# A change to a kernel

A Trainium2 kernel in Tile for eight cores. Each change is traced through the code before it is run; then its result is given, and at the end why.

## The inputs

From the reference program:

~~~python
kernel_name = 'mk_vit_tower_d1_tok_img768_r4_b78b77'
~~~

The reference program's inputs, by name, type and shape, before any split over the cores:

~~~text
x: bfloat16 [64, 12, 224, 224]
L0_tok_channel_weights: bfloat16 [12, 192]
L0_attn_Wqkv_w: bfloat16 [192, 576]
L0_attn_Wqkv_b: bfloat16 [576]
L0_attn_sel_w: bfloat16 [192, 2]
L0_attn_sel_b: bfloat16 [2]
L0_attn_out_w: bfloat16 [192, 192]
L0_attn_out_b: bfloat16 [192]
L0_attn_temperature: bfloat16 [1]
L0_ffn_in_weight: bfloat16 [768, 192]
L0_ffn_in_bias: bfloat16 [768]
L0_ffn_out_weight: bfloat16 [768, 192]
~~~

## The kernel

This version passes the check below.

~~~python
import ml_dtypes
import numpy as np
import concourse.bass as bass
from concourse import mybir
from concourse.replica_groups import get_cc_xor_peer_info
BF = mybir.dt.bfloat16
F32 = mybir.dt.float32
U32 = mybir.dt.uint32
AF = mybir.ActivationFunctionType
OP = mybir.AluOpType
AX = mybir.AxisListType
PSUM = bass.MemoryType.PSUM
GROUPS = (2, 2, 2, 2)
NB = 8
E = 192
HID = 768
NT = 196
NH = 12
TOP = 14
EPS = 1e-5
NEG = -3.0e38
def input_shard_spec():
    return {"x": (("core_a", "core_b", "hbm"), None, None, None)}
class Consts:
    def __init__(self, np_dtype, rows):
        self.parts, self.at, self.width, self.np_dtype, self.rows = [], {}, 0, np_dtype, rows
    def add(self, name, a):
        a = np.asarray(a, np.float32)
        full = np.zeros((self.rows, a.shape[1]), np.float32)
        full[: a.shape[0]] = a
        self.at[name] = (self.width, a.shape)
        self.parts.append(full)
        self.width += a.shape[1]
    def load(self, nc, pool, dt, name, eng):
        arr = np.concatenate(self.parts, 1).astype(self.np_dtype)
        dram = nc.inline_tensor(arr)
        self.tile = pool.tile([self.rows, self.width], dt, name=name)
        eng.dma_start(out=self.tile[:], in_=dram[:, :])
    def __getitem__(self, name):
        o, (p, w) = self.at[name]
        return self.tile[:p, o:o + w]
def make_consts():
    bf = ml_dtypes.bfloat16
    cb = Consts(bf, 128)
    cb.add("S1", np.arange(112)[:, None] // 8 == np.arange(14)[None, :])
    ind = np.zeros((128, 14))
    for j in range(14):
        lo = j * 16 if j < 7 else 16 + (j - 7) * 16
        ind[lo:lo + 16, j] = 1
    cb.add("ind", ind)
    cb.add("mask7", np.arange(84)[:, None] // 12 == np.arange(7)[None, :])
    hm = np.arange(96)[:, None] // 16 == np.arange(6)[None, :]
    cb.add("hmq", 0.25 * hm)
    cb.add("hm12", np.concatenate([np.arange(96)[:, None] // 16 + 6 * a == np.arange(12)[None, :] for a in range(2)], 1))
    cb.add("ident", np.eye(128))
    cb.add("iota", np.tile(np.concatenate([np.arange(0, 196, 2), np.arange(1, 196, 2)])[None], (128, 1)))
    cs = Consts(bf, 13)
    cs.add("rep", np.arange(12)[:, None] == np.arange(84)[None, :] % 12)
    rh = np.zeros((13, 45))
    rl = np.zeros((13, 45))
    for c in range(12):
        rh[c, c] = rh[c, 12 + c] = 1
        rl[c, 32 + c] = 1
    rh[12, 24] = 1
    rl[12, 44] = 1
    cs.add("reph", rh)
    cs.add("repl", rl)
    p1 = np.zeros((12, 128))
    p2 = np.zeros((12, 128))
    for c in range(12):
        p1[c, 45 + c] = p1[c, 57 + c] = 1
        p2[c, c] = 1
    cs.add("place1", p1)
    cs.add("place2", p2)
    e = np.zeros((1, 128))
    e[0, 82] = 1
    cs.add("e82", e)
    e = np.zeros((1, 128))
    e[0, 12] = 1
    cs.add("e12", e)
    cs.add("ones", np.ones((8, 128)))
    cf = Consts(np.float32, 98)
    cf.add("identf", np.eye(98))
    cf.add("tok", 2 * np.arange(98)[:, None] + np.arange(2)[None, :])
    cf.add("bmask", np.eye(8))
    return cb, cs, cf
class Stream:
    def __init__(self, gen, prio, t):
        self.gen, self.prio, self.ready = gen, prio, t
        self.want = next(gen)
class Interleave:
    LAT = 0.2
    def __init__(self, pools):
        self.engine, self.events, self.streams, self.table = {}, {}, [], None
        self.free = {k: [(0.0, i) for i in range(n)] for k, n in pools.items()}
        self.released, self.signalled, self.now = [], [], 0.0
        self.streamed, self.filler = [], None
    def spawn(self, gen, prio):
        self.streams.append(Stream(gen, prio, self.now))
    def release(self, pool, idx):
        self.released.append((pool, idx))
    def signal(self, ev):
        self.signalled.append(ev)
    def start(self, s):
        eng, dur, o = s.want
        t = s.ready
        for ev in o.get("need", ()):
            if ev not in self.events:
                return None
            t = max(t, self.events[ev])
        t = max(t, o.get("at", 0.0))
        if "acq" in o:
            if not self.free[o["acq"]]:
                return None
            t = max(t, min(self.free[o["acq"]])[0])
        if eng:
            t = max(t, self.engine.get(eng, 0.0))
        tab = o.get("tab")
        if tab and tab != self.table:
            t += 1.3
        return t
    def keep_warm(self, until):
        t = max(self.engine.get("PE", 0.0), 8.0)
        n = 0
        while until - t > 0.3:
            seen = sum(c for a, c in self.streamed if a > t - 3.4)
            if seen < 4500:
                n += 1
                self.streamed.append((t, 512))
            t += 0.25
            self.engine["PE"] = t
        slots = [x for x in self.free["b"] if x[0] <= t]
        if n and slots:
            self.filler(min(slots)[1], n)
    def run(self):
        while self.streams:
            best = None
            for s in self.streams:
                t = self.start(s)
                if t is not None and (best is None or (t, s.prio) < best[:2]):
                    best = (t, s.prio, s)
            assert best, [(s.gen.__name__, s.want) for s in self.streams]
            t, _, s = best
            eng, dur, o = s.want
            if eng == "PE":
                self.keep_warm(t)
                self.streamed.append((t, getattr(dur, "cols", 0)))
            send = None
            if "acq" in o:
                slot = min(self.free[o["acq"]])
                self.free[o["acq"]].remove(slot)
                send = slot[1]
            if o.get("tab"):
                self.table = o["tab"]
            end = t + dur
            if eng:
                self.engine[eng] = end
            s.ready = self.now = end + (self.LAT if eng else 0.0)
            try:
                s.want = s.gen.send(send)
            except StopIteration:
                self.streams.remove(s)
            for pool, idx in self.released:
                self.free[pool].append((end + self.LAT, idx))
            for ev in self.signalled:
                self.events[ev] = end + self.LAT
            self.released, self.signalled = [], []
class Pass(float):
    cols = 0
def pe(n, cols):
    t = Pass(n * max(0.0265, cols / 2050.0))
    t.cols = n * cols
    return t
def dve(cols, n=1):
    return n * (0.07 + cols / 960.0)
def act(cols, n=1):
    return n * (0.055 + cols / 1200.0)
def pool_(cols, n=1):
    return n * (0.12 + cols / 600.0)
def kernel(tc, ins, outs):
    nc = tc.nc
    x, out = ins["x"], outs[0]
    cw_d, wqkv_d, bqkv_d = ins["L0_tok_channel_weights"], ins["L0_attn_Wqkv_w"], ins["L0_attn_Wqkv_b"]
    selw_d, selb_d, wo_d, bo_d = ins["L0_attn_sel_w"], ins["L0_attn_sel_b"], ins["L0_attn_out_w"], ins["L0_attn_out_b"]
    temp_d, w1_d, b1_d, w2_d = ins["L0_attn_temperature"], ins["L0_ffn_in_weight"], ins["L0_ffn_in_bias"], ins["L0_ffn_out_weight"]
    V, A, G, T = nc.vector, nc.scalar, nc.gpsimd, nc.tensor
    pid = nc.sync.partition_id()
    cb, cs, cf = make_consts()
    NG = len(GROUPS)
    bases = [sum(GROUPS[:i]) for i in range(NG)]
    XB = 4
    with tc.sbuf_pool(name="x", bufs=1) as xp, tc.sbuf_pool(name="w", bufs=1) as wp, \
            tc.tile_pool(name="ps", bufs=1, space=PSUM) as pp:
        def bank(i, shape, dt=F32):
            return pp.tile(shape, dt, name=f"b{i}")
        xv = x.rearrange("m c (p r) w -> p (m c) (r w)", r=2)
        xt = []
        def load_x(m):
            xt.append(xp.tile([112, 12, 448], BF, name=f"x{m % XB}"))
            nc.sync.dma_start(out=xt[m][:], in_=xv[:, m * 12:(m + 1) * 12, :])
        load_x(0)
        cw = wp.tile([12, E], BF, name="cw")
        nc.scalar.dma_start(out=cw[:], in_=cw_d[:, :])
        cb.load(nc, wp, BF, "cb", nc.scalar)
        cs.load(nc, wp, BF, "cs", nc.scalar)
        cf.load(nc, wp, F32, "cf", nc.scalar)
        selw = wp.tile([96, 2, 2], BF, name="selw")
        G.dma_start(out=selw[:], in_=selw_d.rearrange("(a p) t -> p a t", p=96))
        sc_b = wp.tile([128, 3], BF, name="sc_b")
        G.dma_start(out=sc_b[:, 0:2], in_=selb_d.rearrange("(o t) -> o t", o=1).broadcast_to([128, 2]))
        G.dma_start(out=sc_b[:, 2:3], in_=temp_d.rearrange("(o t) -> o t", o=1).broadcast_to([128, 1]))
        wqkv = wp.tile([96, 2, 576], BF, name="wqkv")
        w1 = wp.tile([128, 6, E], BF, name="w1")
        w2 = wp.tile([128, 6, E], BF, name="w2")
        wo = wp.tile([96, 2, E], BF, name="wo")
        nc.scalar.dma_start(out=w1[:], in_=w1_d.rearrange("(p a) f -> p a f", p=128))
        nc.scalar.dma_start(out=wqkv[:], in_=wqkv_d.rearrange("(a p) f -> p a f", p=96))
        nc.scalar.dma_start(out=w2[:], in_=w2_d.rearrange("(p a) f -> p a f", p=128))
        nc.scalar.dma_start(out=wo[:], in_=wo_d.rearrange("(a p) f -> p a f", p=96))
        b1 = wp.tile([128, 6], BF, name="b1")
        G.dma_start(out=b1[:], in_=b1_d.rearrange("(p a) -> p a", p=128))
        bqkv = wp.tile([96, 6], BF, name="bqkv")
        G.dma_start(out=bqkv[:], in_=bqkv_d.rearrange("(a p) -> p a", p=96))
        bo = wp.tile([1, E], BF, name="bo")
        G.dma_start(out=bo[:], in_=bo_d.rearrange("(o t) -> o t", o=1))
        for m in range(1, XB):
            load_x(m)
        h1s, Es, TTs, TCs, bds, CTs, lnTs = [], [], [], [], [], [], []
        for i in range(2):
            t = wp.tile([128, 2, 4, 128], BF, name=f"h1_{i}")
            G.memset(t[:, :, :, 84:128], 0.0)
            h1s.append(t)
        mhalf = wp.tile([128, 8], F32, name="mhalf")
        G.memset(mhalf[:], -0.5)
        for i, n in enumerate(GROUPS):
            t = wp.tile([84, n * 392 + 64], BF, name=f"E_{i}")
            G.memset(t[:, n * 392:], 0.0)
            Es.append(t)
            t = wp.tile([98, n, 2, 128], BF, name=f"TT_{i}")
            G.memset(t[:, :, :, 24:32], 0.0)
            G.memset(t[:, :, :, 83:128], 0.0)
            G.memset(t[:, :, :, 24:25], 1.0)
            G.memset(t[:, :, :, 44:45], 1.0)
            G.memset(t[:, :, :, 81:82], 1.0)
            TTs.append(t)
            t = wp.tile([98, n, 2, 4, 32], BF, name=f"TC_{i}")
            V.memset(t[:, :, :, :, 12:32], 0.0)
            V.memset(t[:, :, :, :, 12:13], 1.0)
            TCs.append(t)
            t = wp.tile([128, 3, n, 32], BF, name=f"CT_{i}")
            V.memset(t[:], 0.0)
            CTs.append(t)
            t = wp.tile([97, 2, n * 32], BF, name=f"lnT_{i}")
            V.memset(t[96:97, :, :], 1.0)
            lnTs.append(t)
            bds.append(wp.tile([n, n, 32], BF, name=f"bd_{i}"))
        rv = wp.tile([98, 8, NB, 2 * E], BF, name="rv")
        og = rv[:, 0].rearrange("p m (k e) -> p m k e", k=2)
        ov = out.rearrange("b (p k) e -> p b (k e)", k=2)
        il = Interleave({"b": 6, "po": 1, "h1": 2})
        spare = wp.tile([128, 640], BF, name="spare")
        V.memset(spare[:], 0.0)
        def filler(i, n):
            t = bank(i, [128, 512])
            for _ in range(n):
                T.matmul(out=t[:], lhsT=spare[:, 0:128], rhs=spare[:, 128:640], start=True, stop=True)
        il.filler = filler
        W = {}
        def channel_weights():
            cwm = wp.tile([12, 2], F32, name="cwm")
            yield "DVE", 1.0, dict(at=5.0)
            V.tensor_reduce(out=cwm[:, 0:1], in_=cw[:], axis=AX.X, op=OP.add)
            V.tensor_scalar(out=cwm[:, 1:2], in0=cwm[:, 0:1], scalar1=1.0 / E, scalar2=None, op0=OP.mult)
            cwcf = wp.tile([12, E], F32, name="cwcf")
            V.tensor_scalar(out=cwcf[:], in0=cw[:], scalar1=cwm[:, 1:2], scalar2=None, op0=OP.subtract)
            cwc = wp.tile([12, E], BF, name="cwc")
            V.tensor_copy(out=cwc[:], in_=cwcf[:])
            i = yield "PE", 0.2, dict(acq="b")
            pt = bank(i, [96, 2, 12])
            for a in range(2):
                T.transpose(out=pt[:, a, :], in_=cwcf[:, a * 96:(a + 1) * 96], identity=cf["identf"][:12, :12])
            yield "DVE", 0.8, dict(at=7.0)
            cTf = wp.tile([96, 2, 12], F32, name="cTf")
            V.tensor_copy(out=cTf[:], in_=pt[:])
            cT = wp.tile([96, 2, 2, 12], BF, name="cT")
            V.tensor_copy(out=cT[:, :, 0, :], in_=cTf[:])
            V.tensor_tensor(out=cT[:, :, 1, :], in0=cTf[:], in1=cT[:, :, 0, :], op=OP.subtract)
            dsel = wp.tile([96, 2], F32, name="dsel")
            V.tensor_tensor(out=dsel[:], in0=selw[:, :, 1], in1=selw[:, :, 0], op=OP.subtract)
            il.release("b", i)
            W.update(cwc=cwc, cT=cT)
            il.signal("cT")
            i = yield "PE", 0.4, dict(acq="b")
            pq = bank(i, [12, 16])
            for a in range(2):
                T.matmul(out=pq[:, 0:12], lhsT=cTf[:, a, :], rhs=cTf[:, a, :], start=a == 0, stop=a == 1)
            for a in range(2):
                T.matmul(out=pq[:, 12:13], lhsT=cTf[:, a, :], rhs=dsel[:, a:a + 1], start=a == 0, stop=a == 1)
            yield "DVE", 0.8, {}
            mq = wp.tile([12, 13], F32, name="mq")
            V.tensor_scalar(out=mq[:, 0:12], in0=pq[:, 0:12], scalar1=1.0 / E, scalar2=None, op0=OP.mult)
            V.tensor_copy(out=mq[:, 12:13], in_=pq[:, 12:13])
            w3s = wp.tile([12, 50], BF, name="w3s")
            V.memset(w3s[:, 25:37], 0.0)
            V.tensor_copy(out=w3s[:, 0:12], in_=cb["ident"][0:12, 0:12])
            V.tensor_copy(out=w3s[:, 12:25], in_=mq[:])
            V.tensor_tensor(out=w3s[:, 37:50], in0=mq[:], in1=w3s[:, 12:25], op=OP.subtract)
            il.release("b", i)
            i = yield "PE", 0.1, dict(acq="b")
            p3 = bank(i, [84, 50])
            T.matmul(out=p3[:], lhsT=cs["rep"], rhs=w3s[:], start=True, stop=True)
            yield "DVE", 0.6, {}
            w3 = wp.tile([84, 50], BF, name="w3")
            V.tensor_copy(out=w3[:], in_=p3[:])
            sc = wp.tile([128, 3], F32, name="sc")
            V.tensor_copy(out=sc[:, 2:3], in_=sc_b[:, 2:3])
            V.reciprocal(out=sc[:, 0:1], in_=sc[:, 2:3])
            V.tensor_tensor(out=sc[:, 2:3], in0=sc_b[:, 1:2], in1=sc_b[:, 0:1], op=OP.subtract)
            V.tensor_tensor(out=sc[:, 1:2], in0=sc[:, 2:3], in1=sc[:, 0:1], op=OP.mult)
            il.release("b", i)
            W.update(w3=w3, sc=sc)
            il.signal("w3")
        def setup():
            EX = wp.tile([128, 4, 6, TOP], BF, name="EX")
            W["EX"] = EX
            yield "Pool", 2.5, dict(at=6.0)
            G.tensor_scalar(out=EX[:], in0=cb["ident"].rearrange("p (m s) -> p m s", m=4)[:, :, :TOP].unsqueeze(2).to_broadcast([128, 4, 6, TOP]),
                            scalar1=-100.0, scalar2=None, op0=OP.mult)
            for i, n in enumerate(GROUPS):
                G.tensor_scalar(out=bds[i][:], in0=cf["bmask"][:n, :n].unsqueeze(2).to_broadcast([n, n, 32]), scalar1=-1.0, scalar2=None, op0=OP.mult)
            il.signal("EX")
        def ffn_weights():
            cTp = wp.tile([97, 2, 128], BF, name="cTp")
            w1b = wp.tile([128, 6, 97], BF, name="w1b")
            w1t = wp.tile([97, 2, HID], BF, name="w1t")
            wf1 = wp.tile([128, HID], BF, name="wf1")
            wres = wp.tile([128, 193], BF, name="wres")
            W.update(w1t=w1t, wf1=wf1, wres=wres)
            yield "DVE", 0.7, dict(need=["cT"], at=9.0)
            V.memset(cTp[:], 0.0)
            V.memset(cTp[96:97, 1, 81:82], 1.0)
            V.tensor_copy(out=cTp[:96, :, 69:81], in_=W["cT"][:, :, 0, :])
            V.tensor_copy(out=w1b[:, :, 0:96], in_=w1[:, :, 96:192])
            V.tensor_copy(out=w1b[:, :, 96], in_=b1[:])
            for a in range(2):
                i = yield "PE", 0.6, dict(acq="b")
                pw = bank(i, [96 + a, HID], BF)
                for c in range(6):
                    T.transpose(out=pw[:, c * 128:(c + 1) * 128], in_=w1b[:, c, :] if a else w1[:, c, 0:96], identity=cb["ident"])
                if a:
                    yield "DVE", 0.5, {}
                    V.tensor_copy(out=w1t[0:97, 1, :], in_=pw[:])
                else:
                    yield "Act", 0.7, {}
                    A.copy(out=w1t[0:96, 0, :], in_=pw[:])
                il.release("b", i)
            for s in range(2):
                i = yield "PE", 0.6, dict(acq="b")
                pw = bank(i, [128, 384])
                T.matmul(out=pw[:], lhsT=cTp[:96, 0, :], rhs=w1t[0:96, 0, s * 384:(s + 1) * 384], start=True, stop=False)
                T.matmul(out=pw[:], lhsT=cTp[:, 1, :], rhs=w1t[:, 1, s * 384:(s + 1) * 384], start=False, stop=True)
                yield "Act", 0.4, {}
                A.copy(out=wf1[:, s * 384:(s + 1) * 384], in_=pw[:])
                il.release("b", i)
            i = yield "PE", 0.4, dict(acq="b")
            pw = bank(i, [128, 193])
            T.matmul(out=pw[:, 0:E], lhsT=cs["place1"], rhs=cw[:], start=True, stop=False)
            T.matmul(out=pw[:, 0:E], lhsT=cs["place2"], rhs=W["cwc"][:], start=False, stop=True)
            T.matmul(out=pw[:, E:E + 1], lhsT=cs["e82"], rhs=cs["ones"][0:1, 0:1], start=True, stop=True)
            yield "DVE", 0.3, {}
            V.tensor_copy(out=wres[:], in_=pw[:])
            il.release("b", i)
            il.signal("wf1")
        def attention_weights():
            aq = wp.tile([96, 2, 13], F32, name="aq")
            ak = wp.tile([96, 2, 12], F32, name="ak")
            av = wp.tile([96, 2, 32], BF, name="av")
            akm = wp.tile([96, 2, 6, 12], F32, name="akm")
            avm = wp.tile([96, 2, 12, 32], BF, name="avm")
            gh = wp.tile([13, 2, 144], BF, name="gh")
            gbig = wp.tile([45, 12, 45], BF, name="gbig")
            fh = wp.tile([128, 3, E], BF, name="fh")
            W.update(gbig=gbig, fh=fh)
            yield "Pool", 0.8, dict(at=9.0)
            G.memset(av[:], 0.0)
            G.memset(gbig[:], 0.0)
            i = yield "PE", 1.5, dict(acq="b", need=["cT"], at=10.0)
            pa = bank(i, [96, 3, 2, 12])
            for q in range(3):
                for hc in range(2):
                    j = 0
                    for a in range(2):
                        for l in range(2):
                            T.matmul(out=pa[:, q, hc, :], lhsT=wqkv[:, a, q * E + hc * 96:q * E + hc * 96 + 96],
                                     rhs=W["cT"][:, a, l, :], start=j == 0, stop=j == 3)
                            j += 1
            yield "Act", 0.4, {}
            A.copy(out=aq[:, :, 0:12], in_=pa[:, 0])
            A.copy(out=ak[:], in_=pa[:, 1])
            A.copy(out=av[:, :, 0:12], in_=pa[:, 2])
            il.release("b", i)
            yield "Pool", 2.5, {}
            G.tensor_copy(out=aq[:, :, 12], in_=bqkv[:, 0:2])
            G.tensor_copy(out=av[:, :, 12], in_=bqkv[:, 4:6])
            for hc in range(2):
                G.tensor_tensor(out=akm[:, hc], in0=ak[:, hc, :].unsqueeze(1).to_broadcast([96, 6, 12]),
                                in1=cb["hmq"].unsqueeze(2).to_broadcast([96, 6, 12]), op=OP.mult)
            for hc in range(2):
                G.tensor_tensor(out=avm[:, hc], in0=av[:, hc, :].unsqueeze(1).to_broadcast([96, 12, 32]),
                                in1=cb["hm12"][:, hc * 12:hc * 12 + 12].unsqueeze(2).to_broadcast([96, 12, 32]), op=OP.mult)
            i = yield "PE", 0.5, dict(acq="b")
            pg = bank(i, [13, 144])
            for hc in range(2):
                T.matmul(out=pg[:, hc * 72:(hc + 1) * 72], lhsT=aq[:, hc, :], rhs=akm[:, hc], start=True, stop=True)
            yield "DVE", 0.5, {}
            V.tensor_copy(out=gh[:, 0], in_=pg[:])
            V.tensor_tensor(out=gh[:, 1], in0=pg[:], in1=gh[:, 0], op=OP.subtract)
            il.release("b", i)
            i = yield "PE", 0.3, dict(acq="b")
            pb = bank(i, [45, 12, 12])
            T.matmul(out=pb[:], lhsT=cs["reph"], rhs=gh[:, 0], start=True, stop=False)
            T.matmul(out=pb[:], lhsT=cs["repl"], rhs=gh[:, 1], start=False, stop=True)
            yield "Act", 0.5, {}
            A.copy(out=gbig[:, :, 0:12], in_=pb[:])
            A.copy(out=gbig[:, :, 12:24], in_=pb[:])
            A.copy(out=gbig[:, :, 32:44], in_=pb[:])
            il.release("b", i)
            il.signal("gbig")
            for t in range(3):
                i = yield "PE", 0.3, dict(acq="b")
                pw = bank(i, [128, E])
                for hc in range(2):
                    T.matmul(out=pw[:], lhsT=avm[:, hc, 4 * t:4 * t + 4, :], rhs=wo[:, hc, :], start=hc == 0, stop=hc == 1 and t > 0)
                if t == 0:
                    T.matmul(out=pw[:], lhsT=cs["e12"], rhs=bo[:], start=False, stop=True)
                yield "Act", 0.3, {}
                A.copy(out=fh[:, t, :], in_=pw[:])
                il.release("b", i)
            il.signal("fh")
        def pool_image(g, m, s):
            gm = bases[g] + m
            i = yield "PE", pe(48, 14), dict(acq="b", at=8.2 + 3.65 * gm if gm else 5.5)
            xm = xt[gm]
            p1 = bank(i, [128, 2, 14, 12])
            for c in range(12):
                for jh in range(2):
                    for r in range(2):
                        T.matmul(out=p1[:, jh, :, c], lhsT=xm[:, c, r * 224 + jh * 96:r * 224 + jh * 96 + 128],
                                 rhs=cb["S1"], start=r == 0, stop=r == 1)
            if gm + XB < NB:
                load_x(gm + XB)
            h = yield "Act", act(336), dict(acq="h1")
            hh = h1s[h]
            p1v = p1.rearrange("p a (b i) c -> p (a b) (i c)", b=2)
            A.copy(out=hh[:, 0, :, 0:84], in_=p1v)
            yield "DVE", dve(336), {}
            V.tensor_tensor(out=hh[:, 1, :, 0:84], in0=p1v, in1=hh[:, 0, :, 0:84], op=OP.subtract)
            il.release("b", i)
            if m == 0:
                s["p2i"] = yield "PE", pe(8, 7), dict(acq="b")
                s["p2"] = bank(s["p2i"], [128, s["n"], 2, 14])
                il.signal(("p2", g))
            else:
                yield "PE", pe(8, 7), dict(need=[("p2", g)])
            for ih in range(2):
                for jh in range(2):
                    for l in range(2):
                        T.matmul(out=s["p2"][:, m, ih, jh * 7:(jh + 1) * 7], lhsT=hh[:, l, jh * 2 + ih, :],
                                 rhs=cb["ind"][:, jh * 7:(jh + 1) * 7], start=l == 0, stop=l == 1)
            il.release("h1", h)
            il.signal(("pooled", g, m))
        def expand(g, s):
            n, Et = s["n"], Es[g]
            yield "Act", act(28 * n), dict(need=[("pooled", g, m) for m in range(n)])
            hi2 = wp.tile([84, n, 2, 14], BF, name=f"hi2_{g}")
            lo2 = wp.tile([84, n, 2, 14], BF, name=f"lo2_{g}")
            p2 = s["p2"]
            A.copy(out=hi2[:], in_=p2[:84])
            yield "DVE", dve(28 * n), {}
            V.tensor_tensor(out=lo2[:], in0=p2[:84], in1=hi2[:], op=OP.subtract)
            il.release("b", s["p2i"])
            Ev = Et[:, :n * 392].rearrange("p (m l i a j) -> p m l i a j", m=n, l=2, i=2, a=7)
            mk = cb["mask7"].unsqueeze(1).unsqueeze(3).to_broadcast([84, n, 7, 14])
            def half(eng, l, src, ih):
                eng.tensor_tensor(out=Ev[:, :, l, ih], in0=src[:, :, ih, :].unsqueeze(2).to_broadcast([84, n, 7, 14]), in1=mk, op=OP.mult)
            def low():
                yield "Pool", pool_(98 * n), {}
                half(G, 1, lo2, 0)
                yield "Pool", pool_(98 * n), {}
                half(G, 1, lo2, 1)
                il.signal(("Elo", g))
            il.spawn(low(), s["prio"])
            yield "DVE", dve(49 * n, 2), {}
            half(V, 0, hi2, 0)
            half(V, 0, hi2, 1)
            i = yield "PE", pe(6 * n, 25), dict(acq="b", need=[("Elo", g), "w3"])
            p3 = bank(i, [128, n, 2, 25])
            w3 = W["w3"]
            for m in range(n):
                for k in range(2):
                    hi = Et[:, bass.ds(m * 392 + k, 128, step=2)]
                    lo = Et[:, bass.ds(m * 392 + 196 + k, 128, step=2)]
                    T.matmul(out=p3[:, m, k, :], lhsT=hi, rhs=w3[:, 0:25], start=True, stop=False)
                    T.matmul(out=p3[:, m, k, :], lhsT=hi, rhs=w3[:, 25:50], start=False, stop=False)
                    T.matmul(out=p3[:, m, k, :], lhsT=lo, rhs=w3[:, 0:25], start=False, stop=True)
            yield "Act", act(50 * n), {}
            pk = wp.tile([98, n, 2, 25], F32, name=f"pk_{g}")
            A.copy(out=pk[:], in_=p3[:98])
            il.release("b", i)
            yield "DVE", dve(24 * n, 2) + 0.3, {}
            pr = wp.tile([98, n, 2, 12], F32, name=f"pr_{g}")
            V.tensor_tensor(out=pr[:], in0=pk[:, :, :, 0:12], in1=pk[:, :, :, 12:24], op=OP.mult)
            stt = wp.tile([98, 9, n, 2], F32, name=f"st_{g}")
            var, ve, rstd, s1, t1, t2, rr, r2, dd = [stt[:, i] for i in range(9)]
            V.tensor_reduce(out=var, in_=pr[:], axis=AX.X, op=OP.add)
            V.tensor_scalar(out=ve, in0=var, scalar1=EPS, scalar2=None, op0=OP.add)
            yield "Pool", 0.1 + 0.41 * n, {}
            mh = mhalf[:98, :2 * n].rearrange("p (a b) -> p a b", b=2)
            G.tensor_tensor(out=rstd, in0=ve, in1=mh, op=OP.pow)
            ddT = wp.tile([98, 2, n], F32, name=f"ddT_{g}")
            s.update(pk=pk, var=var, rstd=rstd, s1=s1, t2=t2, rr=rr, r2=r2, dd=dd, mh=mh, ddT=ddT)
            il.spawn(features(g, s), s["prio"])
            yield "DVE", 0.3, {}
            sc = W["sc"]
            V.tensor_tensor(out=t1, in0=pk[:, :, :, 24], in1=rstd, op=OP.mult)
            V.tensor_scalar(out=ddT.rearrange("p k n -> p n k"), in0=t1, scalar1=sc[:98, 0:1], scalar2=sc[:98, 1:2], op0=OP.mult, op1=OP.add)
            il.signal(("dd", g))
            i = yield "PE", 0.35, dict(acq="b")
            pd = bank(i, [n, 98, 2])
            for k in range(2):
                T.transpose(out=pd[:, :, k], in_=ddT[:, k, :], identity=cf["identf"])
            yield "DVE", 1.9, {}
            pdf = pd.rearrange("m p k -> m (p k)")
            v16 = wp.tile([n, 16], F32, name=f"v16_{g}")
            i16 = wp.tile([n, 16], U32, name=f"i16_{g}")
            dw_ = wp.tile([n, 196], F32, name=f"dw_{g}")
            V.max(out=v16[:, 0:8], in_=pdf)
            V.match_replace(out=dw_[:], in_to_replace=v16[:, 0:8], in_values=pdf, imm_value=NEG)
            V.max_index(out=i16[:, 0:8], in_max=v16[:, 0:8], in_values=pdf)
            V.max(out=v16[:, 8:16], in_=dw_[:])
            V.max_index(out=i16[:, 8:16], in_max=v16[:, 8:16], in_values=dw_[:])
            bd = bds[g]
            V.tensor_tensor(out=bd[:, :, 0:TOP], in0=i16[:, 0:TOP].unsqueeze(1).to_broadcast([n, n, TOP]),
                            in1=cf["bmask"][:n, :n].unsqueeze(2).to_broadcast([n, n, TOP]), op=OP.mult)
            il.release("b", i)
            R = s["R"]
            i = yield "PE", 0.2, dict(acq="b", need=["EX"])
            pi = bank(i, [128, R + 1])
            T.matmul(out=pi[:, 0:R], lhsT=cs["ones"][:n, :], rhs=bd[:], start=True, stop=True)
            T.matmul(out=pi[:R, R:R + 1], lhsT=bd[:], rhs=cs["ones"][:n, 0:1], start=True, stop=True)
            yield "DVE", dve(32 * n, 2) + 0.1, {}
            S = wp.tile([98, 2, n, 32], BF, name=f"S_{g}")
            for k in range(2):
                V.tensor_scalar(out=S[:, k], in0=pi[:98, 0:R].rearrange("p (m s) -> p m s", m=n), scalar1=cf["tok"][:, k:k + 1], scalar2=None, op0=OP.is_equal)
            ic = wp.tile([R, 1], F32, name=f"ic_{g}")
            V.tensor_copy(out=ic[:], in_=pi[:R, R:R + 1])
            il.release("b", i)
            s.update(S=S, ic=ic)
            il.signal(("S", g))
            il.spawn(masks(g, s), s["prio"])
            TT = TTs[g]
            i = yield "PE", pe(2 * n, 32), dict(acq="b", need=[("TT", g)])
            pt = bank(i, [128, n, 32])
            for m in range(n):
                for k in range(2):
                    T.matmul(out=pt[:, m, :], lhsT=TT[:, m, k, :], rhs=S[:, k, m, :], start=k == 0, stop=k == 1)
            il.signal(("gathered", g))
            yield "DVE", dve(32 * n), {}
            Ts = wp.tile([83, n, 32], BF, name=f"Ts_{g}")
            V.tensor_copy(out=Ts[:], in_=pt[:83])
            il.release("b", i)
            s["Ts"] = Ts
            il.signal(("Ts", g))
            for m0 in range(0, n, 2):
                il.spawn(attend(g, m0, min(2, n - m0), s), s["prio"])
            il.spawn(selected(g, s), s["prio"])
            i = yield "PE", 0.2, dict(acq="b", need=["wf1"])
            phs = bank(i, [R, 193])
            T.matmul(out=phs[:], lhsT=Ts[:], rhs=W["wres"][0:83], start=True, stop=True)
            yield "Act", act(193), {}
            hs = wp.tile([R, 193], F32, name=f"hs_{g}")
            A.copy(out=hs[:], in_=phs[:])
            il.release("b", i)
            s["hs"] = hs
            il.signal(("hs", g))
        def features(g, s):
            n, TT, TC = s["n"], TTs[g], TCs[g]
            pk, rstd, s1, t2, var, rr, r2, dd, mh = [s[k] for k in ("pk", "rstd", "s1", "t2", "var", "rr", "r2", "dd", "mh")]
            P_ = pk[:, :, :, 0:12]
            pn = wp.tile([98, n, 2, 12], F32, name=f"pn_{g}")
            f = lambda a, b: TT[:, :, :, a:b]
            yield "DVE", dve(24 * n) + 0.5, {}
            V.tensor_tensor(out=pn[:], in0=P_, in1=rstd.unsqueeze(3).to_broadcast([98, n, 2, 12]), op=OP.mult)
            V.tensor_scalar(out=s1, in0=rstd, scalar1=1.0, scalar2=None, op0=OP.add)
            V.tensor_tensor(out=t2, in0=s1, in1=var, op=OP.mult)
            V.tensor_tensor(out=t2, in0=t2, in1=s1, op=OP.mult)
            V.tensor_scalar(out=t2, in0=t2, scalar1=EPS, scalar2=None, op0=OP.add)
            def tanh():
                yield "Act", 0.1, dict(need=[("dd", g)])
                A.activation(out=dd, in_=s["ddT"].rearrange("p k n -> p n k"), func=AF.Tanh, scale=0.5)
                il.signal(("tanh", g))
            il.spawn(tanh(), s["prio"])
            yield "Pool", 0.1 + 0.41 * n + 0.4 + pool_(24 * n, 2), {}
            G.tensor_tensor(out=rr, in0=t2, in1=mh, op=OP.pow)
            G.tensor_tensor(out=r2, in0=rr, in1=s1, op=OP.mult)
            G.tensor_copy(out=f(45, 57), in_=P_)
            G.tensor_tensor(out=f(57, 69), in0=P_, in1=f(45, 57), op=OP.subtract)
            yield "Pool", pool_(24 * n, 4), {}
            G.tensor_copy(out=f(0, 12), in_=pn[:])
            G.tensor_copy(out=f(32, 44), in_=pn[:])
            G.tensor_tensor(out=f(12, 24), in0=pn[:], in1=f(0, 12), op=OP.subtract)
            G.tensor_tensor(out=f(69, 81), in0=P_, in1=r2.unsqueeze(3).to_broadcast([98, n, 2, 12]), op=OP.mult)
            yield "Pool", 0.15 + pool_(96 * n), dict(need=[("tanh", g)])
            G.tensor_scalar(out=f(82, 83), in0=dd.unsqueeze(3), scalar1=0.5, scalar2=0.5, op0=OP.mult, op1=OP.add)
            il.signal(("TT", g))
            G.tensor_copy(out=TC.rearrange("p n k b c -> p (n k) b c")[:, :, :, 0:12],
                          in_=pn.rearrange("p n k c -> p (n k) c").unsqueeze(2).to_broadcast([98, 2 * n, 4, 12]))
        def masks(g, s):
            n, R, S, ic, TT = s["n"], s["R"], s["S"], s["ic"], TTs[g]
            io = cb["iota"][:R, :].rearrange("p (k t) -> p k t", k=2)
            kp = wp.tile([98, n, 2], F32, name=f"kp_{g}")
            mb = wp.tile([R, 2, 98], BF, name=f"mb_{g}")
            ST = wp.tile([R, 2, 98], BF, name=f"ST_{g}")
            yield "DVE", dve(64 * n) + 0.3, {}
            V.tensor_reduce(out=kp.rearrange("p n k -> p k n"), in_=S[:], axis=AX.X, op=OP.add)
            V.tensor_scalar(out=kp[:], in0=kp[:], scalar1=-1.0, scalar2=1.0, op0=OP.mult, op1=OP.add)
            V.tensor_scalar(out=mb[:], in0=io, scalar1=ic[:], scalar2=100.0, op0=OP.is_gt, op1=OP.mult)
            s.update(mb=mb, ST=ST)
            il.signal(("mb", g))
            yield "Pool", pool_(74 * n), dict(need=[("gathered", g)])
            G.tensor_tensor(out=TT[:, :, :, 45:82], in0=TT[:, :, :, 45:82], in1=kp.unsqueeze(3).to_broadcast([98, n, 2, 37]), op=OP.mult)
            i = yield "PE", pe(2 * n, 98), dict(acq="b")
            pT = bank(i, [128, n, 2, 98], BF)
            for m in range(n):
                for k in range(2):
                    T.transpose(out=pT[:, m, k, :], in_=TT[:, m, k, :], identity=cb["ident"][:98, :98])
            yield "Act", act(196 * n), {}
            T2 = wp.tile([128, n, 2, 98], BF, name=f"T2_{g}")
            A.copy(out=T2[:], in_=pT[:])
            il.release("b", i)
            s["T2"] = T2
            il.signal(("T2", g))
            for m0 in range(0, n, 2):
                il.spawn(dense(g, m0, min(2, n - m0), s), s["prio"] + 50)
            yield "Pool", 0.75, {}
            G.tensor_scalar(out=ST[:], in0=io, scalar1=ic[:], scalar2=None, op0=OP.is_equal)
            il.signal(("ST", g))
        def attend(g, m0, nn, s):
            Ts, CT, TC = s["Ts"], CTs[g], TCs[g]
            i = yield "PE", pe(12, TOP * nn), dict(acq="b", need=["gbig"])
            pu = bank(i, [45, nn, 12, TOP])
            for h in range(NH):
                T.matmul(out=pu[:, :, h, :], lhsT=W["gbig"][:, h, :], rhs=Ts[0:45, m0:m0 + nn, 0:TOP], start=True, stop=True)
            U = wp.tile([45, nn, 12, TOP], BF, name=f"U_{g}_{m0}")
            yield "Act", act(168 * nn), {}
            A.copy(out=U[:], in_=pu[:])
            yield "DVE", dve(168 * nn), {}
            V.tensor_tensor(out=U[32:45], in0=pu[32:45], in1=U[32:45], op=OP.subtract)
            il.release("b", i)
            for a in range(nn):
                il.spawn(softmax(g, m0 + a, a, U, s), s["prio"])
            i = None
            for a in range(nn):
                if a == 0:
                    i = yield "PE", pe(2, 168), dict(need=[("at", g, m0 + a)], acq="b")
                    pc = bank(i, [128, nn, 168])
                else:
                    yield "PE", pe(2, 168), dict(need=[("at", g, m0 + a)])
                for k in range(2):
                    T.matmul(out=pc[:, a, :], lhsT=TC[:, m0 + a, k].rearrange("p b c -> p (b c)"), rhs=s["at", m0 + a][:, k, :], start=k == 0, stop=k == 1)
            pcv = pc.rearrange("p m (t b j) -> p b m t j", t=3, b=4)
            def part(b):
                o = CT[32 * b:32 * b + 13, :, m0:m0 + nn, 0:TOP].rearrange("p t m j -> p m t j")
                if b % 2:
                    A.copy(out=o, in_=pcv[32 * b:32 * b + 13, b])
                else:
                    V.tensor_copy(out=o, in_=pcv[32 * b:32 * b + 13, b])
            yield "DVE", dve(42 * nn, 2), {}
            for b in range(4):
                part(b)
            il.engine["Act"] = il.engine.get("Act", 0.0) + act(42 * nn, 2)
            il.release("b", i)
            il.signal(("CT", g, m0))
        def softmax(g, m, a, U, s):
            R = s["R"]
            i = yield "PE", pe(4, 196), dict(acq="b", need=[("mb", g), ("T2", g)])
            ps = bank(i, [84, 2, 196])
            for q in range(2):
                T.matmul(out=ps[:, q, :], lhsT=W["EX"][:R, m], rhs=s["mb"][:], start=True, stop=False)
                T.matmul(out=ps[:, q, :], lhsT=U[:, a, q * 6:(q + 1) * 6, :], rhs=s["T2"][0:45, m], start=False, stop=True)
            yield "DVE", dve(392), {}
            nm = wp.tile([84, 2], F32, name=f"nm_{g}_{m}")
            V.tensor_reduce(out=nm[:], in_=ps[:], axis=AX.X, op=OP.max, negate=True)
            yield "Act", act(196, 2) + 0.2, dict(tab="X")
            ex = wp.tile([84, 2, 196], BF, name=f"ex_{g}_{m}")
            sm = wp.tile([84, 2], F32, name=f"sm_{g}_{m}")
            for q in range(2):
                A.activation(out=ex[:, q, :], in_=ps[:, q, :], func=AF.Exp, bias=nm[:, q:q + 1], accum_out=sm[:, q:q + 1])
            il.release("b", i)
            yield "DVE", 0.5, {}
            V.reciprocal(out=sm[:], in_=sm[:])
            dg = wp.tile([84, 2, 84], BF, name=f"dg_{g}_{m}")
            for q in range(2):
                V.tensor_scalar(out=dg[:, q, :], in0=cb["ident"][:84, :84], scalar1=sm[:, q:q + 1], scalar2=None, op0=OP.mult)
            i = yield "PE", pe(4, 84), dict(acq="b")
            pe_ = bank(i, [98, 2, 168])
            for q in range(2):
                for k in range(2):
                    T.matmul(out=pe_[:, k, q * 84:(q + 1) * 84], lhsT=ex[:, q, k * 98:(k + 1) * 98], rhs=dg[:, q, :], start=True, stop=True)
            at = wp.tile([98, 2, 168], BF, name=f"at_{g}_{m}")
            if a % 2:
                yield "Act", act(336), {}
                A.copy(out=at[:], in_=pe_[:])
            else:
                yield "DVE", dve(336), {}
                V.tensor_copy(out=at[:], in_=pe_[:])
            il.release("b", i)
            s["at", m] = at
            il.signal(("at", g, m))
        def selected(g, s):
            n, R = s["n"], s["R"]
            CT, lnT = CTs[g], lnTs[g]
            i = yield "PE", pe(3, 192), dict(acq="b", need=[("CT", g, m0) for m0 in range(0, n, 2)] + [("hs", g), "fh"])
            pz = bank(i, [R, E])
            for t in range(3):
                T.matmul(out=pz[:], lhsT=CT[:, t], rhs=W["fh"][:, t, :], start=t == 0, stop=t == 2)
            yield "DVE", 1.0, {}
            hs = s["hs"]
            h2 = wp.tile([R, E], F32, name=f"h2_{g}")
            V.scalar_tensor_tensor(out=h2[:], in0=pz[:], scalar=hs[:, 192:193], in1=hs[:, 0:E], op0=OP.mult, op1=OP.add)
            il.release("b", i)
            bs = wp.tile([R, 10], F32, name=f"bs_{g}")
            V.bn_stats(out=bs[:, 0:6], in_=h2[:])
            V.bn_aggr(out=bs[:, 6:8], in_=bs[:, 0:6])
            V.tensor_scalar(out=bs[:, 8:9], in0=bs[:, 7:8], scalar1=EPS, scalar2=None, op0=OP.add)
            yield "Pool", 0.5, {}
            G.tensor_tensor(out=bs[:, 9:10], in0=bs[:, 8:9], in1=mhalf[:R, 0:1], op=OP.pow)
            yield "DVE", dve(192), {}
            ln = wp.tile([R, E], BF, name=f"ln_{g}")
            V.tensor_scalar(out=ln[:], in0=h2[:], scalar1=bs[:, 6:7], scalar2=bs[:, 9:10], op0=OP.subtract, op1=OP.mult)
            i = yield "PE", pe(2, R), dict(acq="b")
            pl = bank(i, [96, 2, R], BF)
            for a in range(2):
                T.transpose(out=pl[:, a, :], in_=ln[:, a * 96:(a + 1) * 96], identity=cb["ident"][:R, :R])
            yield "DVE", dve(2 * R), {}
            V.tensor_copy(out=lnT[0:96], in_=pl[:])
            il.release("b", i)
            gs = wp.tile([128, 6, R], BF, name=f"gs_{g}")
            step = 6 if R <= 80 else 3
            w1t = W["w1t"]
            for c0 in range(0, 6, step):
                i = yield "PE", pe(2 * step, R), dict(acq="b", need=["wf1"])
                ph = bank(i, [128, step, R])
                for c in range(step):
                    d = c0 + c
                    T.matmul(out=ph[:, c, :], lhsT=w1t[0:96, 0, d * 128:(d + 1) * 128], rhs=lnT[0:96, 0, :], start=True, stop=False)
                    T.matmul(out=ph[:, c, :], lhsT=w1t[:, 1, d * 128:(d + 1) * 128], rhs=lnT[:, 1, :], start=False, stop=True)
                yield "Act", act(step * R), dict(tab="G")
                A.activation(out=gs[:, c0:c0 + step], in_=ph[:], func=AF.Gelu)
                il.release("b", i)
            i = yield "PE", pe(6, 192), dict(acq="b")
            py = bank(i, [R, E])
            for c in range(6):
                T.matmul(out=py[:], lhsT=gs[:, c, :], rhs=w2[:, c, :], start=c == 0, stop=c == 5)
            yield "DVE", dve(192), {}
            os_ = wp.tile([R, E], BF, name=f"os_{g}")
            V.tensor_tensor(out=os_[:], in0=py[:], in1=h2[:], op=OP.add)
            il.release("b", i)
            s["os"] = os_
            il.signal(("os", g))
        def dense(g, m0, nn, s):
            T2, base = s["T2"], s["base"]
            gd = wp.tile([128, 6, nn, 2, 98], BF, name=f"gd_{(base + m0) // 2 % 2}")
            def hidden(c):
                i = yield "PE", pe(1, 196 * nn), dict(acq="b", need=["wf1"])
                ph1 = bank(i, [128, nn, 2, 98])
                T.matmul(out=ph1[:], lhsT=W["wf1"][:, c * 128:(c + 1) * 128], rhs=T2[:, m0:m0 + nn], start=True, stop=True)
                yield "Act", act(196 * nn), dict(tab="G")
                A.activation(out=gd[:, c], in_=ph1[:], func=AF.Gelu)
                il.release("b", i)
                il.signal(("gd", g, m0, c))
                if c + 2 < 6:
                    il.spawn(hidden(c + 2), s["prio"] + 50)
            il.spawn(hidden(0), s["prio"] + 50)
            il.spawn(hidden(1), s["prio"] + 50)
            j = yield "PE", pe(2 * nn, 192), dict(acq="po", need=["wf1"])
            pz = [pp.tile([98, 2, E], F32, name=f"po{a}") for a in range(nn)]
            for a in range(nn):
                for k in range(2):
                    T.matmul(out=pz[a][:, k, :], lhsT=T2[:, m0 + a, k, :], rhs=W["wres"][:, 0:E], start=k == 0, stop=False)
            for c in range(6):
                yield "PE", pe(2 * nn, 192), dict(need=[("gd", g, m0, c)])
                for a in range(nn):
                    for k in range(2):
                        T.matmul(out=pz[a][:, k, :], lhsT=gd[:, c, a, k, :], rhs=w2[:, c, :], start=False, stop=False)
            yield "PE", pe(2 * nn, 192) + 0.2, dict(need=[("os", g), ("ST", g)])
            for a in range(nn):
                r = slice(32 * (m0 + a), 32 * (m0 + a) + 32)
                for k in range(2):
                    T.matmul(out=pz[a][:, k, :], lhsT=s["ST"][r, k, :], rhs=s["os"][r, :], start=False, stop=k == 1)
            yield "DVE", dve(384), {}
            for a in range(nn):
                (A.copy if a % 2 else V.tensor_copy)(out=og[:, base + m0 + a], in_=pz[a][:])
            il.engine["Act"] = il.engine.get("Act", 0.0) + act(384)
            il.release("po", j)
            il.signal(("og", g, m0))
        def sender(cc, g, s):
            n = s["n"]
            yield "Pool", 1.0, dict(need=[("og", g, m0) for m0 in range(0, n, 2)])
            send(nc, tc, cc, g, s["base"], n, rv, ov, pid)
        with tc.collective(replica_groups=[list(range(8))], shared_outs=[rv[:]], sems=NG) as cc, tc.manual_schedule(engines=ENGINES):
            il.spawn(channel_weights(), 0)
            il.spawn(setup(), 5)
            il.spawn(ffn_weights(), 60)
            il.spawn(attention_weights(), 61)
            for g, n in enumerate(GROUPS):
                s = dict(n=n, base=bases[g], R=32 * n, prio=10 * (g + 1))
                for m in range(n):
                    il.spawn(pool_image(g, m, s), 10 * (g + 1) + m)
                il.spawn(expand(g, s), s["prio"])
                il.spawn(sender(cc, g, s), 0)
            il.run()
ENGINES = {mybir.EngineType.PE, mybir.EngineType.Activation, mybir.EngineType.DVE, mybir.EngineType.Pool, mybir.EngineType.SP}
def send(nc, tc, cc, i, base, n, rv, ov, pid):
    for arm in tc.SwitchCoreId([mybir.EngineType.Pool], n=256):
        rank = arm.logical % 8
        if rank == 0:
            if i == 0:
                cc.wait_entry_barrier(synchronizes=[rv[:, r] for r in range(1, 8)])
            total = 0
            for r in range(1, 8):
                info = get_cc_xor_peer_info(arm.logical + r, xor_bit=r, node_id_4=arm.node_id_4)
                total += bin(info.peer_dma_mask).count("1")
            cc.wait_inc(cc.sems[i], total, acquire=[rv[:, r, base:base + n, :] for r in range(1, 8)])
        else:
            info = get_cc_xor_peer_info(arm.logical, xor_bit=rank, node_id_4=arm.node_id_4)
            cc.remote_dma(rv[:, rank, base:base + n, :], rv[:, 0, base:base + n, :], remote_sem=cc.sems[i],
                          pid=info.peer_pid, routing_id=info.peer_routing_id, dma_engine_mask=info.peer_dma_mask)
    for r in range(8):
        nc.sync.dma_start(out=ov[:, r * NB + base:r * NB + base + n, :], in_=rv[:, r, base:base + n, :], cond=pid == 0, cond_hint=False)
~~~

## The check

Each version is built for the chip and then run in the instruction-level simulator with its race detector on. The run must end, and the outputs must be finite and agree with the reference within bounds. A version can fail by a data race, a semaphore race, a deadlock, NaN or inf, wrong values, a read of memory that it has not written, or a refusal by the build. The simulator fills memory that was never written with NaN and refuses most reads of bytes that still belong to an earlier tile. Tile gives a tile its slot at its first write; tiles of one tag take their slots in the order in which the code first writes them, while other ready work may be reordered; a deadlock over slots is found when the kernel is built.

## Change 1, to the kernel above

~~~diff
--- before.py
+++ after.py
@@ -10,7 +10,7 @@
 OP = mybir.AluOpType
 AX = mybir.AxisListType
 PSUM = bass.MemoryType.PSUM
-GROUPS = (2, 2, 2, 2)
+GROUPS = (3, 3, 2)
 NB = 8
 E = 192
 HID = 768
@@ -84,12 +84,13 @@
     cf.add("tok", 2 * np.arange(98)[:, None] + np.arange(2)[None, :])
     cf.add("bmask", np.eye(8))
     return cb, cs, cf
+BIAS = 0.006
 class Stream:
     def __init__(self, gen, prio, t):
         self.gen, self.prio, self.ready = gen, prio, t
         self.want = next(gen)
 class Interleave:
-    LAT = 0.2
+    LAT = 0.25
     def __init__(self, pools):
         self.engine, self.events, self.streams, self.table = {}, {}, [], None
         self.free = {k: [(0.0, i) for i in range(n)] for k, n in pools.items()}
@@ -137,8 +138,8 @@
             best = None
             for s in self.streams:
                 t = self.start(s)
-                if t is not None and (best is None or (t, s.prio) < best[:2]):
-                    best = (t, s.prio, s)
+                if t is not None and (best is None or t + BIAS * s.prio < best[1]):
+                    best = (t, t + BIAS * s.prio, s)
             assert best, [(s.gen.__name__, s.want) for s in self.streams]
             t, _, s = best
             eng, dur, o = s.want
@@ -158,6 +159,8 @@
             s.ready = self.now = end + (self.LAT if eng else 0.0)
             try:
                 s.want = s.gen.send(send)
+                if s.want[2].get("chain"):
+                    s.ready = end
             except StopIteration:
                 self.streams.remove(s)
             for pool, idx in self.released:
@@ -439,10 +442,12 @@
             il.signal("fh")
         def pool_image(g, m, s):
             gm = bases[g] + m
-            i = yield "PE", pe(48, 14), dict(acq="b", at=8.2 + 3.65 * gm if gm else 5.5)
+            i = yield "PE", pe(12, 14), dict(acq="b", at=9.0 + 3.65 * gm if gm else 5.8)
             xm = xt[gm]
             p1 = bank(i, [128, 2, 14, 12])
             for c in range(12):
+                if c and c % 3 == 0:
+                    yield "PE", pe(12, 14), dict(chain=True)
                 for jh in range(2):
                     for r in range(2):
                         T.matmul(out=p1[:, jh, :, c], lhsT=xm[:, c, r * 224 + jh * 96:r * 224 + jh * 96 + 128],
@@ -811,8 +816,8 @@
         with tc.collective(replica_groups=[list(range(8))], shared_outs=[rv[:]], sems=NG) as cc, tc.manual_schedule(engines=ENGINES):
             il.spawn(channel_weights(), 0)
             il.spawn(setup(), 5)
-            il.spawn(ffn_weights(), 60)
-            il.spawn(attention_weights(), 61)
+            il.spawn(ffn_weights(), 45)
+            il.spawn(attention_weights(), 50)
             for g, n in enumerate(GROUPS):
                 s = dict(n=n, base=bases[g], R=32 * n, prio=10 * (g + 1))
                 for m in range(n):
~~~

### Trace

1. Diff in order.
 - `GROUPS = (3, 3, 2)`: `NG` 4 to 3, bases 0, 3, 6, `R` 96, 96, 64. It resizes the `_{g}` tiles of groups 0 and 1, `cc.sems`, and the `m0` splits.
 - `BIAS` and `LAT = 0.25`: the emission order chosen by `Interleave.run`.
 - The choice is now by `t + BIAS * s.prio`.
 - `chain`: sets `s.ready = end`.
 - `pool_image`: the 48 matmuls into `p1` are split into four yields; `at` is 9.0 + 3.65·gm.
 - Weight stream priorities become 45 and 50.

2. Do the shapes hold for n = 3? `E_` has 3·392+64 = 1240 columns. The last read starts at 2·392+196+1 = 981 and ends at 981+254 = 1235, inside. `p3` is 3·2·25 = 150 fp32, `p2` 84, `pi` 97, and `pT` 3·2·98 bf16 = 1176 B, each under one 2 KiB bank. `mhalf[:98, :6]` fits 8 columns. `EX` has m up to 3. In `selected`, `step = 6 if R <= 80 else 3` gives 3·96 = 288 fp32. All fit.

3. Is the new row slice legal? For m0 = 2, `r = slice(64, 96)`, used as `s["ST"][r, k, :]` and `s["os"][r, :]`: 32 rows from partition 64 on both operands. The Trainium skill's TensorE page lists 0/32/64/96 as tile positions. Within one pass, each `po{a}` sees one row tile for its last additions, so no two row tiles write one bank there.

4. Does chunking break `p1`? Each (jh, c) runs r = 0 with start and r = 1 with stop inside one chunk, so no accumulation is open at a yield. Other streams hold other slots of `b`, because `i` is released only after the subtraction; `keep_warm` takes only a free slot. `load_x(gm + XB)` is still after c = 11, so the `x{m % 4}` readers are all emitted first. That closes.

5. Communication: bases 0, 3, 6 cover images 0-7 once, `sems=NG` gives three semaphores, indices 0, 1, 2. Each group waits on its own semaphore with its own total. Nothing overlaps.

6. `gd`, tag `gd_{(base + m0) // 2 % 2}` in a pool with `bufs=1`. Under (2,2,2,2): g0 to 0, g1 to 1, g2 to 0, g3 to 1, one dense stream per group. Now:
 - g0 m0=0: 0
 - g0 m0=2: 2//2 = 1, so 1
 - g1 m0=0: 3//2 = 1, so 1
 - g1 m0=2: 5//2 = 2, so 0
 - g2 m0=0: 6//2 = 3, so 1.
 The differing sizes share a slot of the largest size. The consecutive streams g0 m0=2 and g1 m0=0 now share `gd_1`.

7. Is the older `gd_1` read out before the newer is written? The writers are `A.activation(out=gd[:, c], ...)` in `hidden`, which needs only `wf1`, T2 and a bank. `hidden` does not acquire `po` and has no event saying that the tag is free. The readers are the PE steps after `j = yield "PE", ..., dict(acq="po", ...)`. `po` has one slot. g0 m0=0 takes it first and gives it back only after `need=[("os", g), ("ST", g)]`. So all reads of g0 m0=2's tile are emitted after os of g0. The model knows nothing of tag slots, so its clock alone decides the order.

8. The clock for g0, roughly. Image 2 starts at 16.3; four chunks of 0.318 and the act, DVE and PE stages give pooled near 19.5. Expand reaches `pk` near 23, `dd` near 26, the 1.9 top-k step ends near 28.7, S near 30. Features' Pool steps put TT near 31.5, gathered near 32, T2 near 34.

9. From T2 to os of g0. `softmax` can start near 34.2. Its exp carries `tab="X"`, which adds 1.3 when the table is G. The dense gelus, six of 0.38 and six of 0.22, become ready near 34.7 and keep winning against an exp start pushed back by 1.3; the bias of 50·0.006 = 0.3 does not offset that. Exps then fall near 39-41.5, `at` near 43, CT near 44.5, then `selected`: PE, DVE 1.0, Pool, transpose, two gelu halves with another table switch near 50, `py`, os near 52.

10. g1 starts three images later: 3·3.65 = 10.95. Its T2 falls near 45 and `hidden(0)` of g1 m0=0 emits its Gelu near 46. Contention can move this by microseconds, but the gap to 52 is about six. In the old grouping, g3 reused g1's `gd_1`, whose reads followed os of g0, at a distance of 21.9 from g0's T2; g2 reused g0's `gd_0`, whose reads needed no os at all. The slack there was therefore large.

11. Follow the order in the queues. `tc.manual_schedule(engines=ENGINES)` is taken to keep emission order on Act and PE. Act reaches the g1 m0=0 Gelu into `gd_1`; the slot waits for release by the reads of g0 m0=2. Those reads on PE stand after the g0 m0=0 matmuls that read `s["os"]`. That os needs `py`, which needs `gs`, written by `A.activation(out=gs[...])` on Act, emitted near 49-50, behind the blocked Gelu. Act is strict FIFO per the Trainium skill's TensorE page. The cycle closes: Act Gelu, slot, PE reads, os, Act `gs`.

12. Would a later placement of that Gelu escape? If it lands after the `gs` gelus but still before the g0 m0=2 reads, Act stalls; PE work emitted in between for g1 that needs later Act copies would close another cycle. It escapes only if g1's T2 slips past os of g0 and the m0=2 pass.

13. Other places: `po`, `b` and `h1` holders make progress by time-gated images; no assertion is evident. The riskiest access is the reuse of `gd_1`; nothing printed orders it, and the estimate puts the write well ahead of the old reads. The forecast is a slot deadlock, found at the build; the uncertainty is the hand-made clock.

Verdict before the run: it deadlocks (chance of passing: 24 in 100).

### Result

The version deadlocked.

~~~text
concourse.bass_interp.DeadlockException: Deadlock detected!
Tile gd_1_1529 (needed by I-1913, InstActivation from kernel.py::784) is waiting for a slot of tag 'gd_1' (without tag= or offset=, a tile's tag is its name) of pool 'w' (bufs=1); all of that tag's slots are held by gd_1_1347.
Tile b0_1931 (needed by I-1932, InstMatmult from kernel.py::782) is waiting for a slot of tag 'b0' (without tag= or offset=, a tile's tag is its name) of pool 'ps' (bufs=1); all of that tag's slots are held by b0_1580.
If the tiles on a line above must be live at the same time, raise bufs= for their tag or give some of them another tag.
Core 0, ins I-1918, InstActivation from kernel.py::784 deadlocked waiting for instruction I-1913, InstActivation from kernel.py::784 to start in instruction I-1918
Core 0, ins I-1926, InstActivation from kernel.py::764 deadlocked waiting for instruction I-1918, InstActivation from kernel.py::784 to start in instruction I-1926
Core 0, ins I-1934, InstMatmult from kernel.py::761 deadlocked waiting for instruction I-1932, InstMatmult from kernel.py::782 to start in instruction I-1934
Core 0, ins I-1935, InstMatmult from kernel.py::762 deadlocked waiting for instruction I-1934, InstMatmult from kernel.py::761 to start in instruction I-1935
Core 0, ins I-1936, InstMatmult from kernel.py::761 deadlocked waiting for instruction I-1935, InstMatmult from kernel.py::762 to start in instruction I-1936
Core 0, ins I-1937, InstMatmult from kernel.py::762 deadlocked waiting for instruction I-1935, InstMatmult from kernel.py::762 to start in instruction I-1937
Core 0, ins I-1937, InstMatmult from kernel.py::762 deadlocked waiting for instruction I-1936, InstMatmult from kernel.py::761 to start in instruction I-1937
Core 0, ins I-1938, InstMatmult from kernel.py::761 deadlocked waiting for instruction I-1935, InstMatmult from kernel.py::762 to start in instruction I-1938
[cut]
~~~

## Trying a fix

Steps 6 to 11 found it. I-1913 (line 784) is a `hidden` Gelu wanting `gd_1_1529`; `gd_1_1347` holds the slot. Behind it stand I-1918 and the `gs` Gelu I-1926 (line 764), which `os` needs. Each dense stream therefore needs its own `gd` tag.

~~~diff
--- before.py
+++ after.py
@@ -776,5 +776,5 @@
         def dense(g, m0, nn, s):
             T2, base = s["T2"], s["base"]
-            gd = wp.tile([128, 6, nn, 2, 98], BF, name=f"gd_{(base + m0) // 2 % 2}")
+            gd = wp.tile([128, 6, nn, 2, 98], BF, name=f"gd_{base + m0}")
             def hidden(c):
                 i = yield "PE", pe(1, 196 * nn), dict(acq="b", need=["wf1"])
~~~

Values 0, 2, 3, 5 and 6 of `base + m0` give five tags, each written by one stream, so no Gelu waits for an older tile. The tags take 18816 bytes per partition instead of 9408; a count of all tiles gives about 205000 against about 212,800, which fits. `po`, `b` and `h1` are handed over by the interleaver, after their last uses are emitted. A hidden second fault or uncounted space remains the risk, and looks small. Chance of passing: 87 in 100.

The patched version passed the check.

The run confirms that separate `gd` tags remove the deadlock and that the added tiles fit; it does not check the byte totals or run on a chip. The patch cures the fault and keeps the whole change, giving up only SBUF space. "Each dense stream therefore needs its own `gd` tag" is too strong: fewer tags would do where the older tile's reads do not depend on work queued behind the next writer.

## Why change 1 failed

The deciding rule is in the code and the message: a tag of the `bufs=1` pool has one slot, and the interleaver's model knows nothing of `gd` slots. The message prints no group, so the pair g0 m0=2 and g1 m0=0 is likely rather than shown. Before the change, the alternation of one dense pass per group and the distance on the emission clock protected the line; no event did.

On a chip. The build stops while the instructions are being ordered, so no program exists and nothing reaches a chip.

The trace in hindsight. The forecast was right. Steps 6, 7 and 11 decided it.

Step 12, "It escapes only if g1's T2 slips past os of g0 and the m0=2 pass", is false: what counts is when the Gelu is emitted, and `hidden` also waits for `wf1`, a `b` bank and Act, so an early T2 could still be harmless.

Steps 8 to 10 rested on a hand-run clock. The result settles that a Gelu waiting for `gd_1` stood ahead of a `gs` Gelu on Act, not the groups or the times that they estimated. Step 11's assumption that emission order is kept on Act is borne out by the printed waits. The patched version passed, so no second fault was hidden behind this one for the check.

To carry over. When a change alters which tile names repeat in a `bufs=1` pool, or the order in which their writers and readers are emitted, list the names in pass order and check that a repeated name's last readers do not depend on work queued behind its next writer.
